# A change to a kernel

A Trainium2 kernel in raw Bass. Each change is traced through the code before it is run; then its result is given, and at the end why.

## The inputs

From the reference program:

~~~python
kernel_name = 'mk_gnn_resnorm_d1_gnn_r8_35aaa1'
_drawn_inputs = setup_inputs
def setup_inputs(seed: int=0):
    np.random.seed(seed)
    _w = jnp.asarray
    def _rec_inputs():
        import jax
        import jax.numpy as jnp
        _gk = jax.random.key(seed)
        x = -0.0005121 + 1.001 * jax.random.normal(jax.random.fold_in(_gk, 1), (6250, 64), jnp.float32)
        src = jax.random.randint(jax.random.fold_in(_gk, 2), (200000,), 0, 6250, jnp.int32)
        dst = jax.random.randint(jax.random.fold_in(_gk, 3), (200000,), 0, 6250, jnp.int32)
        _o = jnp.argsort(dst, stable=True)
        src = src[_o]
        dst = dst[_o]
        edge_attr_64 = -9.77346e-05 + 0.999888 * jax.random.normal(jax.random.fold_in(_gk, 12), (200000, 64), jnp.float32)
        return (x, src, dst, edge_attr_64)
    x, src, dst, edge_attr_64 = _rec_inputs()
    def _L0_gnn_setup():
        import jax, jax.numpy as jnp
        import numpy as np
        N_NODES = 6250
        N_EDGES = 100000
        D_EDGE = 64
        D_NODE = 64
        D_IN = 2 * D_EDGE + D_NODE
        D_HID = 256
        D_OUT = 64
        key = jax.random.key(seed)
        ks = jax.random.split(key, 6)
        node_feat = jax.random.normal(ks[0], (N_NODES, D_NODE), dtype=jnp.float32)
        edge_feat = jax.random.normal(ks[1], (N_EDGES, D_EDGE), dtype=jnp.float32)
        senders = jax.random.randint(ks[2], (N_EDGES,), 0, N_NODES, dtype=jnp.int32)
        receivers = jax.random.randint(ks[3], (N_EDGES,), 0, N_NODES, dtype=jnp.int32)
        W1 = jax.random.normal(ks[4], (D_IN, D_HID), dtype=jnp.float32) * (1.0 / np.sqrt(D_IN))
        b1 = jnp.zeros((D_HID,), dtype=jnp.float32)
        W2 = jax.random.normal(ks[5], (D_HID, D_OUT), dtype=jnp.float32) * (1.0 / np.sqrt(D_HID))
        b2 = jnp.zeros((D_OUT,), dtype=jnp.float32)
        return {'node_feat': node_feat, 'edge_feat': edge_feat, 'senders': senders, 'receivers': receivers, 'W1': W1, 'b1': b1, 'W2': W2, 'b2': b2}
    _L0_gnn_all = _L0_gnn_setup()
    _L0_gnn_in = {k: v for k, v in _L0_gnn_all.items() if k in ('W1', 'b1', 'W2', 'b2')}
    del _L0_gnn_all
    return {'x': x, 'src': src, 'dst': dst, 'edge_attr_64': edge_attr_64, 'L0_gnn_W1': _L0_gnn_in['W1'], 'L0_gnn_b1': _L0_gnn_in['b1'], 'L0_gnn_W2': _L0_gnn_in['W2'], 'L0_gnn_b2': _L0_gnn_in['b2']}
def setup_inputs(seed=0):
    import zlib
    import numpy as np
    out = dict(_drawn_inputs(seed))
    spreads = {'L0_gnn_b1': (0.0, 0.355), 'L0_gnn_b2': (0.0, 0.281)}
    factors = {}
    for name, (base, spread) in spreads.items():
        noise = np.random.default_rng([zlib.crc32(name.encode()), seed]).standard_normal(out[name].shape)
        drawn = base * np.exp(spread * noise) if base else spread * noise
        out[name] = jnp.asarray(drawn.astype(out[name].dtype))
    for name, factor in factors.items():
        out[name] = (out[name] * factor).astype(out[name].dtype)
    return out
~~~

## The kernel

This version passes the check below. Parts that the changes do not touch are left out, as marked.

~~~python
from contextlib import ExitStack
import concourse.bass as bass
from concourse import mybir
from concourse.alu_op_type import AluOpType as ALU
N_NODES = 6250
N_EDGES = 200000
D = 64
D_HID = 256
P = 128
EPS = 1e-05
COLS = 16
QUAD = 4
QUADS = COLS // QUAD
CHUNK = P * COLS
# ... lines 15 to 17 left out
HALF = COLS // HALVES
# ... lines 19 to 32 left out
GT = 4
assert NT % (2 * GT) == 0
FIRST = 2
MINIS = 3
# ... lines 37 to 41 left out
SLOT_GROUPS = -(-N_NODES // GROUP_NODES)
NODE_PAIRS = SLOT_GROUPS // 2
# ... lines 44 to 50 left out
ALL_TILES = NODE_PAIRS * TILES
# ... lines 52 to 59 left out
SLOT_W = 3 * D + 2
# ... lines 61 to 73 left out
assert NODE_PAIRS % 2 == 1 and SLOT_GROUPS * GROUP_NODES <= TABLE_ROWS
# ... lines 75 to 77 left out
def build(nc, x, src, dst, edges, w1, b1, w2, b2, consts, out):
# ... lines 79 to 86 left out
    slot_tab = nc.dram_tensor("slot_tiles", (NODE_PAIRS, P, TILES * SLOT_W), bf16, kind="Internal").ap()
    in_tab = nc.dram_tensor("in_table", (TABLE_ROWS, D), fp32, kind="Internal").ap()
    with ExitStack() as ctx:
        def sb(name, shape, dt=fp32):
            return ctx.enter_context(nc.sbuf_tensor(name, shape, dt))
        def ps(name, shape):
            return ctx.enter_context(nc.psum_tensor(name, shape, fp32))
        def sem(name):
            return ctx.enter_context(nc.semaphore(name))
        cst = sb("cst", [P, 3 * P + 4 + SLOT_COLS + NODE_PAIRS + SLOT_GROUPS])
        ident = cst[:, 0:P]
# ... lines 98 to 103 left out
        pair_first = cst[:, 3 * P + 3 + SLOT_COLS:3 * P + 3 + SLOT_COLS + NODE_PAIRS]
        group_slot = cst[:, 3 * P + 3 + SLOT_COLS + NODE_PAIRS:3 * P + 3 + SLOT_COLS + NODE_PAIRS + SLOT_GROUPS]
        minus_limit = cst[:, 3 * P + 3 + SLOT_COLS + NODE_PAIRS + SLOT_GROUPS:]
        iota_h = sb("iota_h", [P, SLOT_COLS], fp16)
        above_bf = sb("above_bf", [P, P], bf16)
        nothing = sb("nothing", [P, 6 * D], bf16)
# ... lines 110 to 128 left out
        win_at = sb("win_at", [1, 1 + N_CHUNKS, HALVES], i32)
        shift = sb("shift", [P, 1])
        flag_i = sb("flag_i", [P, 1], i32)
        feat = [sb(f"feat{b}", [P, COLS, D]) for b in range(2)]
        rest = sb("rest", [P, COLS, D])
        parts_flat = [sb(f"parts{b}", [P, COLS * (1 + SLOT_W)], bf16) for b in range(2)]
        parts = [flat[:, :].rearrange("p (c w) -> p c w", c=COLS) for flat in parts_flat]
        same = [sb(f"same{b}", [P, QUAD, P], bf16) for b in range(2)]
        hot_flat = [sb(f"onehot{b}", [P, COLS * WINDOW], bf16) for b in range(2)]
        onehot = [flat[:, :].rearrange("p (a n w) -> p a n w", n=WINDOW, w=2) for flat in hot_flat]
        iota_twice = sb("iota_twice", [P, WINDOW, 2], bf16)
        payload = [sb(f"payload{b}", [P, COLS, D]) for b in range(2)]
        again_sign = [sb(f"again_sign{b}", [P, COLS]) for b in range(2)]
# ... lines 142 to 148 stand in the diff
        b2s = sb("b2s", [P, 1])
        stats = sb("stats", [P, GT, 6])
        mv = sb("mv", [P, GT, 2])
        var_eps = sb("var_eps", [P, GT])
        minus_half = sb("minus_half", [P, GT])
        in_now = sb("in_now", [P, D])
        rstd = sb("rstd", [P, GT])
        with ExitStack() as early:
            def sb_early(name, shape, dt=fp32):
                return early.enter_context(nc.sbuf_tensor(name, shape, dt))
            rows_i1 = sb_early("rows_i1", [N_CHUNKS, CHUNK], i32)
            share_f = sb_early("share_f", [P, MINI, TILES])
            node_i = sb_early("node_i", [P, MINI, TILES], i32)
# ... lines 162 to 176 left out
        with ExitStack() as middle:
            def sb_middle(name, shape, dt=fp32):
                return middle.enter_context(nc.sbuf_tensor(name, shape, dt))
            with ExitStack() as sharing:
                to_slot = [sharing.enter_context(nc.sbuf_tensor(f"to_slot{m}", [P, MINI, SLOT_COLS], bf16)) for m in range(MINIS)]
                slots_out = [sharing.enter_context(nc.sbuf_tensor(f"slots_out{b}", [P, NODE_PAIRS, MINIS, SLOT_W], bf16))
                             for b in range(2)]
            to_node = sb_middle("to_node", [P, OH_BUFS, HOT], bf16)
            apart = sb_middle("apart", [P, APARTS, HOT], bf16)
            slot_rel = [sb_middle(f"slot_rel{r}", [P, PART_TILES]) for r in range(RING)]
            halves_sum = [sb_middle(f"halves_sum{k}", [P, HOT]) for k in range(4)]
            used = (OH_BUFS + APARTS) * HOT // 2 + RING * PART_TILES + 4 * HOT
            sb_middle("end_sharing", [P, MINIS * MINI * SLOT_COLS // 2 + NODE_PAIRS * MINIS * SLOT_W - used])
# ... lines 190 to 199 stand in the diff
        sb("room", [P, CHUNK + 2 * MINI * TILES + (3 * MINI * RANKS + MINI * BATCH_TILES + 2 * RANKS) // 2
                    + max(3 * CHUNK, (MINI + 1) * RANKS // 2)])
        psum = ps("psum", [P, 8, 512])
        bank = [psum[:, n, :] for n in range(8)]
        ps_nodes = bank[0]
        ps_pay = bank[1]
# ... lines 206 to 212 stand in the diff
        s_row = [sem(f"s_row{n}") for n in range(2)]
        s_w = sem("s_w")
        s_x = sem("s_x")
        s_xz = sem("s_xz")
        s_share_f = sem("s_share_f")
        RANK_PIECES = [(a, min(512, RANKS - a)) for a in range(0, RANKS, 512)]
        ps_totals = bank[2][0:BATCH_TILES, 0:2 * BATCHES_OF_RANKS * SLOT_GROUPS]
        ps_over = bank[2][:, 2 * BATCHES_OF_RANKS * SLOT_GROUPS:2 * BATCHES_OF_RANKS * SLOT_GROUPS + 2]
        s_first = sem("s_first")
        s_totals = sem("s_totals")
        s_one = sem("s_one")
        s_zero = sem("s_zero")
        s_pad = sem("s_pad")
# ... lines 226 to 259 left out
        s_slot_in = [sem(f"s_slot_in{r}") for r in range(RING)]
        s_slot_rel = sem("s_slot_rel")
        s_to_node = sem("s_to_node")
        s_tile = sem("s_tile")
        s_to_node_act = sem("s_to_node_act")
        s_apart = sem("s_apart")
        s_flush = sem("s_flush")
        s_fold = sem("s_fold")
        s_folded = sem("s_folded")
        s_reload = sem("s_reload")
        s_ina = sem("s_ina")
        s_agg = sem("s_agg")
# ... lines 272 to 280 stand in the diff
        s_y = sem("s_y")
        s_half = sem("s_half")
        s_yT = sem("s_yT")
        s_yTs = sem("s_yTs")
        s_st = sem("s_st")
        s_ag = sem("s_ag")
        s_mv = sem("s_mv")
        s_rs = sem("s_rs")
        s_ln = sem("s_ln")
        s_out = sem("s_out")
        PRE_WIDE = 6
        PRE_EARLY = 13
# ... lines 293 to 298 left out
        class Mode:
            def __init__(self, n, cols=COLS, window=False, share=False, sums=False, only=0):
                self.n, self.cols, self.window, self.share, self.sums, self.only = n, cols, window, share, sums, only
                self.quads = [(QUAD * q, min(QUAD, cols - QUAD * q)) for q in range(-(-cols // QUAD))]
# ... lines 303 to 340 left out
        def sums_before(mode, u):
            for g in range(NODE_PAIRS - 1):
# ... lines 343 to 346 left out
        ROUNDS = -(-NODE_PAIRS // 2)
# ... lines 348 to 371 left out
        def tiles_of(t, g, lead=0):
            if isinstance(g, int) and g == GROUPS:
                return t[lead + NT * P:lead + (NT + 1) * P, :]
            return t[bass.ds(g * (GT * P) + lead, GT * P), :].rearrange("(p t) d -> p (t d)", t=GT)
        def tiles_in(g):
            return 1 if isinstance(g, int) and g == GROUPS else GT
        def tile_cols(t, g, n):
            return t[:, bass.ds(g * GT, n), :]
        def all_groups(e, group):
            for g in range(GROUPS + 1):
                group(g, g % 2)
        @block.sync
        def _(e):
# ... lines 385 to 392 left out
            def load_chunk(d, b, pads=1):
                at, parts_of = d * CHUNK, (P, P)
# ... lines 395 to 397 left out
                for h, n in enumerate(parts_of):
                    e.dma_start(feat[b][0:n, h * HALF:(h + 1) * HALF, :],
                                edges[bass.ds(at + h * HALF_EDGES, n * HALF), :].rearrange(
# ... lines 401 to 406 left out
            def step(c, i, b, mode, at):
                if not (isinstance(c, int) and c + 2 >= N_CHUNKS):
                    e.wait_ge(s_rest, c + 3)
                    load_chunk(c + 2, b)
                if mode.share:
                    e.wait_ge(s_slot_ev, CHUNK_ROUNDS * (at + 1) + BANKS)
                    e.dma_start(slot_tab[:, :, bass.ds(at * (MINIS * SLOT_W), MINIS * SLOT_W)].rearrange("g p w -> p g w"),
                                slots_out[b][:, :, :, :].rearrange("p g m w -> p g (m w)")).then_inc(s_slot_out[b], 16)
                if mode is SUMMING:
                    for k in range(RING, PARTS * NODE_PAIRS):
                        if SUM_FROM[at] < first_tile(k - RING + 1) <= SUM_FROM[at + 1]:
                            e.wait_ge(s_tile, first_tile(k - RING + 1) + OH_BUFS)
                            load_part(k // PARTS, k % PARTS)
            for b in range(2):
# ... lines 421 to 428 stand in the diff
            with nc.allow_non_contiguous_dma(reason="64 biases, twice"):
                for h in range(2):
                    e.dma_start(b2s[D * h:D * (h + 1), :], b2.rearrange("(n a) -> n a", a=1)).then_inc(s_w, 16)
            def first_pieces(i):
                assert PART_FROM[RING] <= MINIS * 2 * (SHARE_PAIRS // 2)
                if i == 0:
                    for b in range(2):
                        e.wait_ge(s_slot_out[b], 16 * (SHARE_PAIRS // 2 + 1))
                for k in (2 * i, 2 * i + 1):
                    p, z = divmod(k, PIECES)
                    lo, hi = PART_FROM[p:p + 2]
                    a, z = (lo + (hi - lo) * (z + y) // PIECES for y in range(2))
# ... lines 441 to 446 left out
            e.dma_start(xs[:, 0:NT, :].rearrange("p (g t) d -> p g (t d)", t=GT),
                        x[0:NT * P, :].rearrange("(g p t) d -> p g (t d)", p=P, t=GT)).then_inc(s_x, 16)
            e.dma_start(xs[0:REST, NT, :], x[NT * P:, :]).then_inc(s_x, 16)
            summing_loop(e, step)
            def load_table(g, b, k, s):
                n = tiles_in(g)
                e.dma_start(tabs[b][:, k, 0:n * D], tiles_of(out_tab, g, k * TABLE_ROWS)).then_inc(s, 16)
# ... lines 454 to 485 left out
            def group(g, b):
                if g + 2 <= GROUPS:
                    e.wait_ge(s_sum, g + 1)
# ... lines 489 to 491 left out
        def _(e):
            e.sem_inc(s_free, 1)
            e.memset(aggT[:, :], 0.0).then_inc(s_wadd, 1)
# ... lines 495 to 502 left out
            def add_chunk(c, i, b, mode, at):
                e.wait_ge(s_tgt, c + 1)
                for t in range(mode.cols):
                    if t % QUAD == 0:
                        e.wait_ge(s_ev, quad_no(c, mode) + t // QUAD + 3)
                    at = bass.IndirectOffsetOnAxis(ap=target[b][:, t:t + 1], axis=0)
                    if mode.window:
# ... lines 510 to 513 left out
                        e.indirect_dma_start(out_tab, at, payload[b][:, t, :], None,
                                             element_offset=k * TABLE_ROWS * D, compute_op=ALU.add).then_inc(s_tab[k], 16)
                    else:
                        e.wait_ge(s_in, 16 * (COLS * (c - N_CHUNKS) + t + 1))
                        e.nop(nofuse=True)
                        e.indirect_dma_start(in_tab if mode is BY_DST else out_tab, at, payload[b][:, t, :], None,
                                             compute_op=ALU.add).then_inc(s_in, 16)
                    if t == QUAD - 1:
                        e.sem_inc(s_free, 1)
            def add_pair(i, mode, at):
                for b in range(2):
                    add_chunk(2 * i + b, i, b, mode, at)
# ... lines 526 to 542 left out
            def group(g, b):
                e.wait_ge(s_ag, g + 1)
                e.tensor_tensor(rstd[:, 0:tiles_in(g)], var_eps[:, 0:tiles_in(g)], minus_half[:, 0:tiles_in(g)],
                                ALU.pow).then_inc(s_rs, 1)
                e.wait_ge(s_ln, g + 1)
                if g == GROUPS:
                    e.dma_start(out[NT * P:N_NODES, :], xs[0:REST, NT, :]).then_inc(s_out, 16)
                else:
                    e.dma_start(tiles_of(out, g), tile_cols(xs, g, GT).rearrange("p r d -> p (r d)")).then_inc(s_out, 16)
            all_groups(e, group)
            e.wait_ge(s_out, 16 * (GROUPS + 1))
        @block.scalar
        def _(e):
# ... lines 556 to 558 left out
            def code_rows(n, q):
                code, own = quad_rows(n, q)
                e.activation(code, own, ACT.Copy, bias=float(CODE)).then_inc(s_rows_code[n], 1)
            for n in range(2):
                e.wait_ge(s_row[n], 64)
                e.activation(rows_f[n][:, :], rows_i[n][:, :], ACT.Copy).then_inc(s_f[n], 1)
                if n == 0:
                    code_rows(0, 0)
            for w, (n, a, z) in enumerate(TBATCH):
                e.wait_ge(s_tp, w + 1)
                e.activation(cols_f[n][:, :, a:z].rearrange("p c j -> p j c"),
                             bank[w % 4][:, 0:(z - a) * N_CHUNKS].rearrange("p (j c) -> p j c", c=N_CHUNKS),
                             ACT.Copy).then_inc(s_te, 1)
            def split_hi(i, c, b):
                e.wait_ge(s_feat[b], 32 * (i + 1))
                e.wait_ge(s_quad, QUADS * c + 1)
                e.activation(parts[b][:, :, 1:1 + D], feat[b][:, :, :], ACT.Copy).then_inc(s_hi, 1)
            def put_nodes(s, b):
                e.activation(parts[b][:, SHARE_FROM:COLS, 1 + 3 * D:1 + SLOT_W],
                             share_nodes[:, bass.ds(s, 1), :, :].rearrange("p a k w -> p (a k) w"),
                             ACT.Copy).then_inc(s_nodes_in, 1)
            def split_mid(c, b):
                e.wait_ge(s_rest, c + 3)
                e.activation(parts[b][:, :, 1 + D:1 + 2 * D], rest[:, :, :], ACT.Copy).then_inc(s_mid, 1)
            def slots(i, s, b, rounds):
                for r in rounds:
# ... lines 585 to 588 left out
                    n = min(2, NODE_PAIRS - g)
                    e.activation(slots_out[b][:, g:g + n, m, :],
                                 ps_share[r % BANKS][:, 0:n * SLOT_W].rearrange("p (g w) -> p g w", w=SLOT_W),
                                 ACT.Copy).then_inc(s_slot_ev, 1)
            def chunk(c, i, b, mode, at, ahead=True):
                ahead = ahead and not is_final(c)
                before = sums_before(mode, at)
                if ahead and not mode.share:
                    split_hi(i + b, c + 1, 1 - b)
                for q in range(QUADS):
                    if q < len(mode.quads):
# ... lines 600 to 604 left out
                        e.activation(payload[b][:, t:t + n, :], quad[:, :, 1:D + 1], ACT.Copy)
                        e.activation(again_sign[b][:, t:t + n], quad[:, :, 0], ACT.Sign, bias=minus_limit,
                                     scale=unweight).then_inc(s_ev, 1)
                    if mode.sums:
                        tiles_to_nodes(at, q)
# ... lines 610 to 613 left out
                    if mode.share:
                        if q == 0:
                            split_hi(i + b, c + 1, 1 - b)
                            put_nodes(at + 1, 1 - b)
                        rounds = range(MINIS * q, MINIS * q + MINIS)
                        slots(i, at, b, rounds[:MID_AFTER])
                        if q == 1:
                            split_mid(c + 1, 1 - b)
                        slots(i, at, b, rounds[MID_AFTER:])
            def to_far(g, i):
# ... lines 624 to 628 left out
                e.activation(apart[:, n % APARTS, :], iota_h[:, 0:HOT], ACT.Abs, bias=slot_rel[p % RING][:, k:k + 1],
                             scale=-1.0).then_inc(s_apart, 1)
            def from_far(g, i):
# ... lines 632 to 634 left out
                e.activation(to_node[:, node_buf(g, i), :], apart[:, n % APARTS, :], ACT.Relu, bias=1.0,
                             scale=-1.0).then_inc(s_to_node_act, 1)
            def tiles_to_nodes(u, q):
# ... lines 638 to 642 left out
                for part in range(len(ends) + 1):
# ... lines 644 to 646 left out
                    for k in range(0, len(mine), APARTS):
                        for at in mine[k:k + APARTS]:
                            to_far(*at)
                        for at in mine[k:k + APARTS]:
                            from_far(*at)
            def flush(g):
# ... lines 653 to 656 left out
                for k in range(4):
                    last = e.activation(halves_sum[k][:, :], ps_share[k][:, 0:HOT], ACT.Copy)
                    if k % 2:
                        last.then_inc(s_flush, 1)
            def put_sums(g, h, c):
                e.wait_ge(s_fold, 2 * g + (h + 2))
                e.activation(aggT[D:2 * D, bass.ds(g * PAIR_NODES + GROUP_NODES * h, GROUP_NODES)], ps_fold[c % 2],
                             ACT.Copy).then_inc(s_folded, 1)
# ... lines 665 to 670 left out
            e.activation(share_f[:, :, :].rearrange("p k (c m) -> p k c m", m=MINIS),
                         cols_f[0][:, FIRST:END_SHARE, SHARE_FROM:COLS].rearrange("p c (m k) -> p k c m", m=MINIS),
                         ACT.Copy).then_inc(s_share_f, 1)
# ... lines 674 to 677 left out
            for n in range(BATCHES_OF_RANKS):
                for j, (a, w) in enumerate(RANK_PIECES):
                    e.wait_ge(s_ranks, len(RANK_PIECES) * n + j + 1)
                    e.activation(first_slot[:, :, :].rearrange("p g t -> p (g t)")[:, a:a + w], all_ranks[:, a:a + w],
                                 ACT.Copy).then_inc(s_first, 1)
# ... lines 683 to 686 left out
            flush(NODE_PAIRS - 1)
            e.wait_ge(s_pre, PRE_FLAG)
            again = e.value_load(flag_i[0:1, 0:1], min_val=0, max_val=1)
            with e.If(again > 0):
                prologue(PAIRS)
                with e.Fori(PAIRS, 2 * PAIRS - 1) as i:
                    for b in range(2):
                        chunk(2 * i + b, i, b, BY_DST, None)
                for b in range(2):
                    chunk(4 * PAIRS - 2 + b, 2 * PAIRS - 1, b, BY_DST, None, b == 0)
                prologue(2 * PAIRS)
                with e.Fori(2 * PAIRS, 2 * PAIRS + SHARE_PAIRS - 1) as i:
                    for b in range(2):
                        chunk(2 * i + b, i, b, SHARE_BY_SRC, None)
# ... lines 701 to 720 stand in the diff
                if g >= 2:
                    e.wait_ge(s_yT, g - 1)
                e.activation(yT[b][0:rows, 0:cols], ps_y[b][0:rows, 0:cols],
                             ACT.Identity, bias=b2s[0:rows, :]).then_inc(s_yTs, 1)
            def group(g, b):
# ... lines 726 to 740 stand in the diff
            steps = [0]
            def step(ins):
                steps[0] += 1
                ins.then_inc(s_pre, 1)
                e.wait_ge(s_pre, steps[0])
            e.memset(zeros[:, :, :], 0.0).then_inc(s_zero, 1)
            e.memset(ones[:, :], 1.0).then_inc(s_one, 1)
            e.memset(minus_half[:, :], -0.5)
            step(e.memset(win_at[:, :, :], 0))
            for s, first in ((s_wadd, 1), (s_rest, 2), (s_quad, QUADS + 1),
                             (s_tile, OH_BUFS), (s_slot, CHUNK_ROUNDS), (s_slot_ev, BANKS), (s_flush, 2), (s_fold, 1), (s_folded, 1), (s_to_node_act, 1),
                             (s_slot_out[0], 16), (s_slot_out[1], 16)):
                e.sem_inc(s, first)
            e.wait_ge(s_cst, 16)
            e.tensor_copy(ident_bf[:, :], ident).then_inc(s_one, 1)
# ... lines 756 to 758 left out
            e.tensor_tensor(fold_mat[:, :], ident[:, 0:D], ident[:, D:2 * D], ALU.add)
# ... lines 760 to 767 left out
            e.tensor_scalar(spare_row[:, :], part_no, float(SPARE), None, ALU.add).then_inc(s_one, 1)
            def code_rows(q):
                code, own = quad_rows(0, q)
                e.tensor_scalar(code, own, CODE, None, ALU.add).then_inc(s_rows_rest, 1)
# ... lines 772 to 779 left out
            for h in range(HALVES):
                last = e.tensor_scalar(diag[:, h, :], ident[0:N_CHUNKS, 0:N_CHUNKS], lowest[:, h:h + 1], None, ALU.mult)
# ... lines 782 to 785 left out
            step(e.tensor_scalar(cols_code[0][:, :, :], cols_f[0][:, :, :], float(CODE), None, ALU.add))
            e.wait_ge(s_b, 1)
            lows = HALVES * N_CHUNKS
            step(e.tensor_copy(base[:, :, :].rearrange("p h c -> p (h c)"), bank[7][:, 0:lows]))
            step(e.tensor_copy(win_at[:, 1:, :].rearrange("p c h -> p h c"),
                               bank[7][0:1, 0:lows].rearrange("p (h c) -> p h c", h=HALVES)))
            step(e.tensor_reduce(is_wide[:, :], bank[7][:, lows:lows + HALVES], AX.X, ALU.max))
# ... lines 793 to 795 left out
            for h in range(HALVES):
                cols = slice(HALF * h, HALF * (h + 1))
                last = e.scalar_tensor_tensor(rel[:, :, cols], cols_f[1][:, :, cols], shift[:, 0:1],
                                              base[:, h, :].rearrange("p (c k) -> p c k", k=1).to_broadcast(
                                                  [P, N_CHUNKS, HALF]), ALU.add, ALU.subtract)
# ... lines 801 to 822 left out
            def nodes_of(n):
# ... lines 824 to 827 left out
                high, both = (v[:, :, :].rearrange("p k (c m) -> p k c m", m=MINIS) for v in (node_hi_i, node_i))
                for k in range(MINI // 2 * n, MINI // 2 * (n + 1)):
                    e.tensor_copy(by_chunk[:, k, :, :, 0], high[:, k, :, :])
                    last = e.tensor_tensor(by_chunk[:, k, :, :, 1], both[:, k, :, :], high[:, k, :, :], ALU.subtract)
                step(last)
            def ranks():
                for n in range(BATCHES_OF_RANKS):
# ... lines 835 to 837 left out
                    for k in range(MINI - 1):
                        step(e.tensor_tensor(before[:, k + 1, :, :], before[:, k, :, :], in_group[:, k, :, :], ALU.add))
                    if n > 0:
                        e.wait_ge(s_totals, n)
                    step(e.tensor_tensor(counts[:, :, :], before[:, MINI - 1, :, :], in_group[:, MINI - 1, :, :], ALU.add))
# ... lines 843 to 852 left out
                    step(e.tensor_tensor(place[:, :, :, :].rearrange("p k g t -> p k (g t)"),
                                         before[:, :, :, :].rearrange("p k g t -> p k (g t)"),
                                         first_slot[:, :, :].rearrange("p (a g) t -> p a (g t)", a=1).to_broadcast(
                                             [P, MINI, RANKS]), ALU.add))
                    step(e.tensor_tensor(place[:, :, :, :], place[:, :, :, :], in_group[:, :, :, :], ALU.mult))
                    step(e.tensor_tensor(half_sum, place[:, :, 0:7, :], place[:, :, 7:14, :], ALU.add))
                    step(e.tensor_tensor(quarter_sum, half_sum[:, :, 0:3, :], half_sum[:, :, 3:6, :], ALU.add))
                    e.tensor_tensor(eighth_sum[:, :, 0, :], quarter_sum[:, :, 0, :], quarter_sum[:, :, 1, :], ALU.add)
                    step(e.tensor_tensor(eighth_sum[:, :, 1, :], quarter_sum[:, :, 2, :], half_sum[:, :, 6, :], ALU.add))
                    by_chunk = slot[:, BATCH_CHUNKS * n:BATCH_CHUNKS * (n + 1), :].rearrange("p c (m k) -> p k c m", m=MINIS)
                    eighths = [eighth_sum[:, :, h, :].rearrange("p k (c m) -> p k c m", m=MINIS) for h in range(2)]
                    for k in range(MINI):
                        last = e.tensor_tensor(by_chunk[:, k, :, :], eighths[0][:, k, :, :], eighths[1][:, k, :, :], ALU.add)
                    step(last)
            def flags():
# ... lines 868 to 873 left out
                step(e.tensor_scalar(pair_first, pair_first, shift[:, 0:1], None, ALU.add))
            def split_rest(c, b):
# ... lines 876 to 878 left out
                e.tensor_tensor(rest[:, :, :], feat[b][:, :, :], parts[b][:, :, 1:1 + D],
                                ALU.subtract).then_inc(s_rest, 1)
            def split_lo(c, b):
                e.wait_ge(s_mid, c + 1)
                e.tensor_tensor(parts[b][:, :, 1 + 2 * D:1 + 3 * D], rest[:, :, :],
# ... lines 884 to 889 left out
            def add_window(c, b, ats, h):
# ... lines 891 to 893 left out
                at = ats[h]
                e.tensor_tensor(aggT[0:D, bass.ds(at, WINDOW)], aggT[0:D, bass.ds(at, WINDOW)],
                                ps_win[1 - b][h], ALU.add).then_inc(s_wadd, 1)
# ... lines 897 to 913 left out
            def relative(g, p):
# ... lines 915 to 917 left out
                e.scalar_tensor_tensor(slot_rel[p % RING][:, 0:n], slots_in[p % RING][:, 0:n, 3 * D],
                                       pair_first[:, bass.ds(g, 1)], slots_in[p % RING][:, 0:n, 3 * D + 1],
                                       ALU.subtract, ALU.add).then_inc(s_slot_rel, 1)
            def tiles_to_nodes(tiles):
                for g, i in (divmod(n, TILES) for n in tiles):
# ... lines 923 to 927 left out
                    if i == PART_FROM[p]:
                        if p + 1 < PARTS:
                            relative(g, p + 1)
                        elif g + 1 < NODE_PAIRS:
# ... lines 932 to 939 left out
            def targets(c, b, d, mode):
                e.wait_ge(s_ev, quad_no(c, mode) + len(mode.quads) + 2)
                e.wait_ge(s_free, c + 1)
                n = mode.cols
# ... lines 944 to 1008 left out
            def chunk(c, i, b, mode, at, d=None, ahead=True):
                if mode.share:
                    sharing_chunk(c, i, b, mode, at)
                    return
                d = c if d is None else d
                if mode.sums:
                    summing_chunk(c, i, b, mode, at)
# ... lines 1016 to 1042 left out
            e.memset(xs[96:P, NT, :], 0.0).then_inc(s_xz, 1)
# ... lines 1044 to 1051 left out
            with e.If(again > 0):
                e.tensor_scalar(cols_code[1][:, :, :], cols_f[1][:, :, :], float(CODE), None, ALU.add).then_inc(s_codes, 1)
# ... lines 1054 to 1066 left out
                    c = 2 * (2 * PAIRS + SHARE_PAIRS - 1) + b
                    chunk(c, 0, b, SHARE_BY_SRC, None, c - (2 * N_CHUNKS - FIRST), b == 0)
                e.wait_ge(s_wadd, HALVES * (N_CHUNKS + 1) + 2)
                with e.Fori(0, N_TILES) as i:
                    e.wait_ge(s_inT, i + 1)
                    cols = aggT[0:D, bass.ds(i * P, P)]
                    e.scalar_tensor_tensor(cols, bank[0][0:D, 0:P], is_wide[0:D, 0:1], cols, ALU.mult, ALU.add).then_inc(s_ina, 1)
                e.wait_ge(s_ina, N_TILES + 1)
                e.wait_ge(s_reload, 16 * OUT_TABLES * 2)
            e.wait_ge(s_wadd, HALVES * (N_CHUNKS + 1) + 2)
            e.sem_inc(s_in_ready, 1)
            def sum_tables(g, b):
                n = tiles_in(g)
# ... lines 1080 to 1089 stand in the diff
                if g >= 2:
                    e.wait_ge(s_ln, g - 1)
                if g < GROUPS:
                    back = ps_back[b][:, 0:2 * P].rearrange("p (t h d) -> p h t d", h=2, d=D)
                    mine, own = (v.rearrange("p (h t) d -> p h t d", h=2) for v in (y[b], tile_cols(xs, g, n)))
                    e.tensor_tensor(mine, own, back, ALU.add).then_inc(s_y, 1)
                else:
                    e.tensor_tensor(y[b][:, 0:1, :], tile_cols(xs, g, n),
                                    ps_back[b][:, 0:D].rearrange("p (t d) -> p t d", d=D), ALU.add).then_inc(s_y, 1)
                e.wait_ge(s_y, g + 1)
                for t in range(n):
                    last = e.bn_stats(stats[:, t, :], y[b][:, t, :])
                last.then_inc(s_st, 1)
                e.wait_ge(s_st, g + 1)
                for t in range(n):
                    last = e.bn_aggr(mv[:, t, :], stats[:, t, :])
# ... lines 1106 to 1124 stand in the diff
            for w, (n, a, z) in enumerate(TBATCH):
                if w == 0:
                    e.wait_ge(s_cst, 16)
                if a == 0:
                    e.wait_ge(s_f[n], 1)
                if w >= 4:
                    e.wait_ge(s_te, w - 3)
                for j in range(a, z):
                    last = e.transpose(bank[w % 4][:, (j - a) * N_CHUNKS:(j - a + 1) * N_CHUNKS],
                                       rows_f[n][:, j // HALF * HALF_EDGES + j % HALF:(j // HALF + 1) * HALF_EDGES:HALF], ident[0:N_CHUNKS, 0:N_CHUNKS])
                last.then_inc(s_tp, 1)
            e.wait_ge(s_one, 6)
            e.wait_ge(s_pre, PRE_WIDE)
            lows = HALVES * N_CHUNKS
            e.matmul(bank[7][:, 0:lows], ones[0:N_CHUNKS, :], diag[:, :, :].rearrange("p h c -> p (h c)"), start=True, stop=True)
            e.matmul(bank[7][:, lows:lows + HALVES], ones[0:N_CHUNKS, :], wide[:, :], start=True, stop=True).then_inc(s_b, 1)
            e.wait_ge(s_te, 2 * BATCHES)
            e.wait_ge(s_pre, PRE_EARLY)
            def ranks():
                flat = counts[:, :, :].rearrange("p g t -> p (g t)")
                first_slots = slot_row[:, :, :].rearrange("p g t -> p (g t)")
                for n in range(BATCHES_OF_RANKS):
                    e.wait_ge(s_pre, PRE_GROUPS[n])
                    e.wait_ge(s_first, len(RANK_PIECES) * n)
                    for j, (a, w) in enumerate(RANK_PIECES):
                        e.matmul(bank[4 + j][:, 0:w], above_bf[:, :], flat[:, a:a + w], start=True, stop=False)
                        e.matmul(bank[4 + j][:, 0:w], ones_bf[0:1, :], first_slots[:, a:a + w], start=False,
# ... lines 1152 to 1174 left out
            def slot_round(s, b, r):
# ... lines 1176 to 1181 left out
                for g in range(first, min(first + 2, NODE_PAIRS)):
# ... lines 1183 to 1187 left out
            def sum_tiles(g, i):
# ... lines 1189 to 1192 left out
                both = (i, i + 1)
                for j in both:
# ... lines 1195 to 1199 left out
                def product(j, k, h, bank_no, cols, begin, end):
                    p, rows = part_of(j), halves[h]
                    return e.matmul(ps_share[bank_no + h][cols, 0:HOT],
                                    slots_in[p % RING][rows, j - PART_FROM[p], D * k:D * (k + 1)],
                                    to_node[rows, node_buf(g, j), :], start=begin, stop=end)
                for j in both:
# ... lines 1206 to 1210 left out
                for j in both:
                    cols = slice(D * (j % 2), D * (j % 2 + 1))
                    for h in range(2):
                        last = product(j, 2, h, 2, cols, j < 2, j >= TILES - 2)
                last.then_inc(s_tile, 2)
            def fold(g, h, c):
# ... lines 1217 to 1219 left out
                e.wait_ge(s_folded, 2 * g + (h + 1))
                e.matmul(ps_fold[c % 2], fold_mat[:, :], halves_sum[h][:, :], start=True, stop=False)
                e.matmul(ps_fold[c % 2], fold_mat[:, :], halves_sum[2 + h][:, :], start=False, stop=True).then_inc(s_fold, 1)
            def chunk(c, i, b, mode, at, d=None):
                d = c if d is None else d
                before = sums_before(mode, at)
# ... lines 1226 to 1228 left out
                for q in range(QUADS):
# ... lines 1230 to 1250 left out
                    if mode.share:
                        for r in range(MINIS * q, MINIS * q + MINIS):
                            slot_round(at, b, r)
                    if mode.window:
                        if q == QUADS - 1:
                            if mode.sums and sums_before(mode, at - 1) is not None:
                                e.wait_ge(s_folded, 2 * sums_before(mode, at - 1) + 3)
                            sum_windows(c, b)
                        if mode.sums:
                            for n in unit_tiles(at, q)[::2]:
# ... lines 1261 to 1263 left out
            e.matmul(bank[3][:, 0:WINDOW], nothing[:, 0:P], nothing[:, 0:WINDOW], start=True, stop=True)
# ... lines 1265 to 1271 left out
            again = e.value_load(flag_i[0:1, 0:1], min_val=0, max_val=1)
            with e.If(again > 0):
                e.wait_ge(s_codes, 1)
                e.wait_ge(s_rows_code[1], QUADS)
                with e.Fori(PAIRS, 2 * PAIRS) as i:
                    for b in range(2):
                        chunk(2 * i + b, i, b, BY_DST, None, 2 * i + b - N_CHUNKS)
                with e.Fori(2 * PAIRS, 2 * PAIRS + SHARE_PAIRS) as i:
                    for b in range(2):
                        chunk(2 * i + b, i, b, SHARE_BY_SRC, None, 2 * i + b - (2 * N_CHUNKS - FIRST))
                with e.Fori(0, N_TILES) as i:
                    e.wait_ge(s_inl, 16 * i + 16)
# ... lines 1284 to 1313 stand in the diff
                        last = e.matmul(ps_y[b][D * h:D * (h + 1), 0:cols], w2s[:, m, :], hid[b][:, m, cols * h:cols * (h + 1)],
                                        start=(m == 0), stop=(m == 1))
# ... lines 1316 to 1323 stand in the diff
                else:
                    last = e.transpose(ps_back[b][:, 0:D], yT[b][0:D, 0:P], ident[0:D, 0:D])
# ... lines 1326 to 1349 stand in the diff
    from concourse import bacc
    from concourse.bass_utils import run_bass_kernel_spmd
    part = np.arange(P, dtype=np.float32)[:, None]
    consts = np.concatenate([np.eye(P, dtype=np.float32), np.tile(part.T, (P, 1)),
                             np.exp2(POW - part), np.exp2(part - POW - 3), part, (part < part.T),
                             np.tile(np.arange(SLOT_COLS), (P, 1)),
                             np.arange(NODE_PAIRS)[None, :] * PAIR_NODES + (part >= SLOTS) * GROUP_NODES,
                             np.tile(np.arange(SLOT_GROUPS) * SLOTS, (P, 1)),
                             np.full((P, 1), -2.5 / 8)], axis=1).astype(np.float32)
    inputs = {"x": x, "src": src, "dst": dst, "edge_attr": edge_attr_64, "w1": L0_gnn_W1, "b1": L0_gnn_b1,
              "w2": L0_gnn_W2, "b2": L0_gnn_b2, "consts": consts}
    arrays = {f"in_{k}": np.ascontiguousarray(v) for k, v in inputs.items()}
# ... lines 1362 to 1368 left out
~~~

## The check

Each version is built for the chip and then run in the instruction-level simulator with its race detector on. The run must end, and the outputs must be finite and agree with the reference within bounds. A version can fail by a data race, a semaphore race, a deadlock, NaN or inf, wrong values, a read of memory that it has not written, or a refusal by the build. The simulator fills memory that was never written with NaN and refuses most reads of bytes that still belong to an earlier tile.

## Change 1, to the kernel above

~~~diff
--- before.py
+++ after.py
@@ -142,7 +142,7 @@
         aggT = sb("aggT", [2 * D, TABLE_ROWS])
         target = [sb(f"target{b}", [P, COLS], i32) for b in range(2)]
         w1io = sb("w1io", [P, D_HID])
-        w1xo = sb("w1xo", [P, D_HID])
+        w1xx = sb("w1xx", [P, D_HID])
         fold_mat = sb("fold_mat", [P, D])
         w2s = sb("w2s", [P, 2, D])
         b1s = sb("b1s", [P, 2])
@@ -190,10 +190,10 @@
             slots_in = [sb_middle(f"slots_in{r}", [P, PART_TILES, SLOT_W], bf16) for r in range(RING)]
             xs = sb_middle("xs", [P, N_TILES, D])
         tabs = [feat[b][:, :, :].rearrange("p (k t) d -> p k (t d)", k=OUT_TABLES) for b in range(2)]
-        x_out = [rest[:, 2 * GT * b:2 * GT * (b + 1), :].rearrange("p (t w) d -> p t (w d)", w=2) for b in range(2)]
+        tab_sum = [rest[:, GT * b:GT * (b + 1), :].rearrange("p t d -> p (t d)") for b in range(2)]
         hid = [payload[b][:, :, :].rearrange("p (m t) d -> p m (t d)", m=2) for b in range(2)]
-        xT_both = parts_flat[0][:, 0:4 * GT * P].bitcast(fp32)
-        xT = [xT_both[:, GT * P * b:GT * P * (b + 1)] for b in range(2)]
+        xT_both = parts_flat[0][:, 0:2 * GT * P].bitcast(fp32)
+        xT = [xT_both[:, GT // 2 * P * b:GT // 2 * P * (b + 1)] for b in range(2)]
         yT_both, y_both = (hot_flat[n][:, :].bitcast(fp32) for n in range(2))
         yT = [yT_both[:, 2 * P * b:2 * P * (b + 1)] for b in range(2)]
         y = [y_both[:, GT * D * b:GT * D * (b + 1)].rearrange("p (t d) -> p t d", d=D) for b in range(2)]
@@ -206,7 +206,8 @@
         ps_win = [[bank[2 + b][D * h:D * (h + 1), 0:WINDOW] for h in range(HALVES)] for b in range(2)]
         ps_share = bank[4:8]
         ps_y = bank[2:4]
-        ps_back = bank[6:8]
+        ps_back = [bank[2 + b][:, 2 * P:4 * P] for b in range(2)]
+        ps_hid = [bank[4 + 2 * m:6 + 2 * m] for m in range(2)]
         ps_fold = [bank[n][D:2 * D, 0:HOT] for n in (3, 2)]
         all_ranks = psum[:, 4:8, :].rearrange("p a k -> p (a k)")[:, 0:RANKS]
         s_cst = sem("s_cst")
@@ -272,9 +273,10 @@
         GROUPS = NT // GT
         s_load = [sem(f"s_load{b}") for b in range(2)]
         s_sum = sem("s_sum")
-        s_xg = sem("s_xg")
+        s_added = sem("s_added")
         s_nt = sem("s_nt")
         s_cat = sem("s_cat")
+        s_xt = sem("s_xt")
         s_h = sem("s_h")
         s_relu = sem("s_relu")
         s_o = sem("s_o")
@@ -421,8 +423,8 @@
                 load_chunk(b, b)
             early_chunks(step)
             e.dma_start(w1io[:, :], w1[0:2 * D, :]).then_inc(s_w, 16)
-            e.dma_start(w1xo[0:D, :], w1[2 * D:3 * D, :]).then_inc(s_w, 16)
-            e.dma_start(w1xo[D:2 * D, :], w1[D:2 * D, :]).then_inc(s_w, 16)
+            for h in range(2):
+                e.dma_start(w1xx[D * h:D * (h + 1), :], w1[2 * D:3 * D, :]).then_inc(s_w, 16)
             e.dma_start(w2s[:, :, :], w2.rearrange("(a p) n -> p a n", p=P)).then_inc(s_w, 16)
             with nc.allow_non_contiguous_dma(reason="256 biases, once"):
                 e.dma_start(b1s[:, :], b1.rearrange("(a p) -> p a", p=P)).then_inc(s_w, 16)
@@ -701,20 +703,23 @@
                 for b in range(2):
                     chunk(2 * (2 * PAIRS + SHARE_PAIRS - 1) + b, 2 * PAIRS + SHARE_PAIRS - 1, b, SHARE_BY_SRC, None, b == 0)
             def out_of_transposes(g, b):
-                n = tiles_in(g) * P
-                e.wait_ge(s_nt, g + 1)
+                rows, cols = (P, 2 * P) if g < GROUPS else (D, P)
+                e.wait_ge(s_xt, g + 1)
                 if g >= 2:
                     e.wait_ge(s_h, 2 * g - 2)
-                e.activation(xT[b][:, 0:n], bank[b][:, 0:n], ACT.Copy).then_inc(s_cat, 1)
+                e.activation(xT[b][0:rows, 0:cols], bank[b][0:rows, 0:cols], ACT.Copy).then_inc(s_cat, 1)
             def rectify(g, b):
                 n = tiles_in(g)
                 if g >= 2:
                     e.wait_ge(s_o, g - 1)
                 for m in range(2):
                     e.wait_ge(s_h, 2 * g + m + 1)
-                    e.activation(hid[b][:, m, 0:n * P].rearrange("h (t p) -> h t p", t=n),
-                                 bank[4 + m][:, 0:n * P].rearrange("h (p t) -> h t p", t=n), ACT.Relu,
-                                 bias=b1s[:, m:m + 1]).then_inc(s_relu, 1)
+                    if g < GROUPS:
+                        to = hid[b][:, m, :].rearrange("f (k h p) -> f h k p", h=2, p=P)
+                        both = psum[:, 4 + 2 * m:6 + 2 * m, 0:2 * P].rearrange("f h (p k) -> f h k p", p=P)
+                    else:
+                        to, both = hid[b][:, m, 0:P], ps_hid[m][0][:, 0:P]
+                    e.activation(to, both, ACT.Relu, bias=b1s[:, m:m + 1]).then_inc(s_relu, 1)
             def biased(g, b):
                 rows, cols = (P, 2 * P) if g < GROUPS else (D, P)
                 e.wait_ge(s_o, g + 1)
@@ -726,15 +731,16 @@
                 if g + 1 <= GROUPS:
                     rectify(g + 1, 1 - b)
                 biased(g, b)
-                if g + 2 <= GROUPS:
-                    out_of_transposes(g + 2, b)
+                if g + 3 <= GROUPS:
+                    out_of_transposes(g + 3, 1 - b)
             e.wait_ge(s_w, 16 * W_LOADS)
+            out_of_transposes(0, 0)
             for h in range(2):
                 put_sums(NODE_PAIRS - 1, h, N_CHUNKS)
-            out_of_transposes(0, 0)
+            out_of_transposes(1, 1)
             e.wait_ge(s_agg, 1)
             rectify(0, 0)
-            out_of_transposes(1, 1)
+            out_of_transposes(2, 0)
             all_groups(e, group)
         @block.vector
         def _(e):
@@ -1080,10 +1086,23 @@
                 e.wait_ge(s_load[b], 16 * OUT_TABLES * (g // 2 + 1))
                 e.tensor_tensor(tabs[b][:, 0:2, 0:n * D], tabs[b][:, 0:2, 0:n * D], tabs[b][:, 2:4, 0:n * D],
                                 ALU.add).then_inc(s_half, 1)
-                e.tensor_copy(x_out[b][:, 0:n, 0:D], tile_cols(xs, g, n)).then_inc(s_xg, 1)
                 e.wait_ge(s_half, g + 1)
-                both = [tabs[b][:, k, 0:n * D].rearrange("p (t d) -> p t d", d=D) for k in range(2)]
-                e.tensor_tensor(x_out[b][:, 0:n, D:2 * D], both[0], both[1], ALU.add).then_inc(s_sum, 1)
+                if g >= 2:
+                    e.wait_ge(s_nt, g - 1)
+                e.tensor_tensor(tab_sum[b][:, 0:n * D], tabs[b][:, 0, 0:n * D], tabs[b][:, 1, 0:n * D],
+                                ALU.add).then_inc(s_sum, 1)
+            def add_tables(g, b):
+                e.wait_ge(s_nt, g + 1)
+                e.wait_ge(s_cat, g + 1)
+                if g == 0:
+                    e.wait_ge(s_folded, 2 * NODE_PAIRS + 1)
+                n = tiles_in(g)
+                sides = min(n, 2)
+                cols = n * P // sides
+                for h in range(sides):
+                    at = aggT[D:2 * D, g * (GT * P) + h:g * (GT * P) + n * P:sides]
+                    last = e.tensor_tensor(at, at, bank[b][D * h:D * (h + 1), 2 * P:2 * P + cols], ALU.add)
+                last.then_inc(s_added, 1)
             def group(g, b):
                 n = tiles_in(g)
                 e.wait_ge(s_yT, g + 1)
@@ -1106,19 +1125,20 @@
                 last.then_inc(s_mv, 1)
                 e.wait_ge(s_mv, g + 1)
                 e.tensor_scalar(var_eps[:, 0:n], mv[:, 0:n, 1], EPS, None, ALU.add).then_inc(s_ag, 1)
+                if g + 4 <= GROUPS:
+                    sum_tables(g + 4, b)
                 if g + 3 <= GROUPS:
-                    e.wait_ge(s_nt, g + 2)
-                    sum_tables(g + 3, 1 - b)
+                    add_tables(g + 3, 1 - b)
                 e.wait_ge(s_rs, g + 1)
                 for t in range(n):
                     last = e.tensor_scalar(tile_cols(xs, g, n)[:, t, :], y[b][:, t, :], mv[:, t, 0:1], rstd[:, t:t + 1],
                                            ALU.subtract, ALU.mult)
                 last.then_inc(s_ln, 1)
             e.wait_ge(s_x, 32)
-            for b in range(2):
-                sum_tables(b, b)
-            e.wait_ge(s_nt, 1)
-            sum_tables(2, 0)
+            for g in range(4):
+                sum_tables(g, g % 2)
+                if g < 3:
+                    add_tables(g, g % 2)
             all_groups(e, group)
         @block.tensor
         def _(e):
@@ -1284,30 +1304,51 @@
                     e.wait_ge(s_ina, i + 1)
                     e.nop(nofuse=True)
                     e.transpose(bank[0][0:D, 0:P], in_now[:, :], ident).then_inc(s_inT, 1)
-            def transposes(g, b):
-                e.wait_ge(s_sum, g + 1)
-                e.wait_ge(s_xg, g + 1)
+            def x_turned(g, b):
                 if g >= 2:
                     e.wait_ge(s_cat, g - 1)
+                    e.wait_ge(s_added, g - 1)
                 n = tiles_in(g)
-                for t in range(n):
-                    last = e.transpose(bank[b][:, t:n * P:n], x_out[b][:, t, :], ident)
+                sides, turns = min(n, 2), (n + 1) // 2
+                for k in range(turns):
+                    last = e.transpose(bank[b][0:D * sides, k:turns * P:turns],
+                                       tile_cols(xs, g, n)[:, 2 * k:2 * k + sides, :].rearrange("p t d -> p (t d)"), ident)
+                last.then_inc(s_xt, 1)
+            def sum_turned(g, b):
+                e.wait_ge(s_sum, g + 1)
+                n = tiles_in(g)
+                sides, turns = min(n, 2), (n + 1) // 2
+                for k in range(turns):
+                    last = e.transpose(bank[b][0:D * sides, 2 * P + k:2 * P + turns * P:turns],
+                                       tab_sum[b][:, P * k:P * k + D * sides], ident)
                 last.then_inc(s_nt, 1)
-            def hidden_sums(g, m):
+            def hidden_own(g, b):
+                e.wait_ge(s_cat, g + 1)
+                if g > 0:
+                    e.wait_ge(s_relu, 2 * g)
                 n = tiles_in(g)
-                if g > 0:
-                    e.wait_ge(s_relu, 2 * g + m - 1)
-                e.matmul(bank[4 + m][:, 0:n * P], w1io[:, m * P:(m + 1) * P], aggT[:, g * (GT * P):g * (GT * P) + n * P],
-                         start=True, stop=False)
-            def hidden_own(g, b, m):
+                sides = min(n, 2)
+                cols = n * P // sides
+                for k in range(2):
+                    for h in range(sides):
+                        m = (k + h) % 2
+                        e.matmul(ps_hid[m][h][:, 0:cols], w1xx[D * h:D * (h + 1), m * P:(m + 1) * P],
+                                 xT[b][D * h:D * (h + 1), 0:cols], start=True, stop=False)
+            def hidden_sums(g):
+                e.wait_ge(s_added, g + 1)
                 n = tiles_in(g)
-                e.wait_ge(s_cat, g + 1)
-                e.matmul(bank[4 + m][:, 0:n * P], w1xo[:, m * P:(m + 1) * P], xT[b][:, 0:n * P],
-                         start=False, stop=True).then_inc(s_h, 1)
+                sides = min(n, 2)
+                cols = n * P // sides
+                for m in range(2):
+                    for h in range(sides):
+                        last = e.matmul(ps_hid[m][h][:, 0:cols], w1io[:, m * P:(m + 1) * P],
+                                        aggT[:, g * (GT * P) + h:g * (GT * P) + n * P:sides], start=False, stop=True)
+                    last.then_inc(s_h, 1)
             def outputs(g, b):
                 e.wait_ge(s_relu, 2 * g + 2)
                 if g >= 2:
                     e.wait_ge(s_yTs, g - 1)
+                    e.wait_ge(s_y, g - 1)
                 sides, cols = (2, 2 * P) if g < GROUPS else (1, P)
                 for m in range(2):
                     for h in range(sides):
@@ -1316,8 +1357,6 @@
                 last.then_inc(s_o, 1)
             def back(g, b):
                 e.wait_ge(s_yTs, g + 1)
-                if g >= 2:
-                    e.wait_ge(s_y, g - 1)
                 if g < GROUPS:
                     for t in range(2):
                         last = e.transpose(ps_back[b][:, P * t:P * (t + 1)], yT[b][:, P * t:P * (t + 1)], ident)
@@ -1326,24 +1365,28 @@
                 last.then_inc(s_yT, 1)
             def group(g, b):
                 if g + 1 <= GROUPS:
-                    for m in range(2):
-                        hidden_sums(g + 1, m)
-                        hidden_own(g + 1, 1 - b, m)
+                    hidden_own(g + 1, 1 - b)
+                    hidden_sums(g + 1)
+                if g == 0:
+                    x_turned(2, 0)
+                    sum_turned(2, 0)
                 outputs(g, b)
-                if g + 2 <= GROUPS:
-                    transposes(g + 2, b)
+                if g + 3 <= GROUPS:
+                    x_turned(g + 3, 1 - b)
+                    sum_turned(g + 3, 1 - b)
                 back(g, b)
             e.wait_ge(s_in_ready, 1)
             e.wait_ge(s_w, 16 * W_LOADS)
+            e.wait_ge(s_x, 32)
+            for b in range(2):
+                x_turned(b, b)
             e.wait_ge(s_flush, 2 * NODE_PAIRS + 2)
             for m in range(2):
                 fold(NODE_PAIRS - 1, m, N_CHUNKS)
-                hidden_sums(0, m)
-            transposes(0, 0)
-            transposes(1, 1)
-            for m in range(2):
-                hidden_own(0, 0, m)
-            e.wait_ge(s_folded, 2 * NODE_PAIRS + 1)
+            hidden_own(0, 0)
+            for b in range(2):
+                sum_turned(b, b)
+            hidden_sums(0)
             all_groups(e, group)
 def kernel(x, src, dst, edge_attr_64, L0_gnn_W1, L0_gnn_b1, L0_gnn_W2, L0_gnn_b2):
     import numpy as np
~~~

### Trace

1. Hunks in order.
- `w1xo` becomes `w1xx`, same shape.
- `x_out` (in `rest`) becomes `tab_sum`, 256 fp32 per buffer. `xT` shrinks to 256 columns per buffer.
- `ps_back` moves from banks 6 and 7 to columns 256:512 of banks 2 and 3, beside `ps_y`. `ps_hid[m][h]` names banks 4, 5 and 6, 7.
- `s_xg` goes; `s_added` and `s_xt` come.
- The sync loads put w1[128:192] on both halves of `w1xx`.
- ScalarE: `out_of_transposes` waits on `s_xt` and copies 256 columns; `rectify` reads two banks; copies run three groups ahead.
- VectorE: `sum_tables` writes `tab_sum`; the new `add_tables` adds PSUM columns 256:512 of bank[b] into `aggT[D:2D]`.
- TensorE: `transposes` splits into `x_turned` (columns 0:256 of bank[b]) and `sum_turned` (columns 256:512); the hidden matmuls are rearranged and the `s_y` wait moves to `outputs`.

2. Weights. The old loads on `s_w` were w1io, two w1xo, w2s, b1s and two b2s, seven in all. The new ones are also seven, so `16 * W_LOADS` still fits. The table sums formerly met w1[64:128] through `w1xo[D:2D]`. Now they are added to `aggT[D:2D]`, whose weights in `w1io` are the same rows. The algebra holds.

3. Do the column orders agree? For g=0, n=4 gives sides=2 and turns=2. Turn k reads tiles 2k and 2k+1, writing tile 2k on partitions 0:64 and tile 2k+1 on 64:128, at columns k, k+2, and so on. Column c=2p+k on side h is node 4p+2k+h = 2c+h. `aggT[..., g*512+h : g*512+512 : 2]` has node 2c+h at column c. `rectify` splits c into (p k) and stores (k h p), so tile 2k+h lands at its old place. At g=12, n=1, sides=1 and columns 0:128 are plain. Values agree.

4. Operands. `hidden_own` pairs `w1xx[64:128]` with `xT[64:128]`, so the starts match. Its four products go to banks 4, 7, 6 and 5, so different row tiles never share a bank, and each `start=True` clears only its own bank. `hidden_sums` then accumulates with `start=False` in each. In `add_tables` one input is in SBUF and one in PSUM, within the one-PSUM-input rule. `aggT` spans `TABLE_ROWS`, and the last columns used are 6144:6272.

5. Who writes `xs` before TensorE reads it? Both DMAs increment `s_x`, and TensorE waits 32. Rows 106:128 of tile 48 come from `e.memset(xs[96:P, NT, :], 0.0)`; the sync wait on `s_xz` is in left-out lines. The later overwrite of `xs` waits `s_yT` g+1, which follows `x_turned(g)` in TensorE program order, and MATMULs complete in that order.

6. Early use of banks 0 and 1 by `x_turned(0)` and `(1)`. `s_in_ready` comes from VectorE after its last chunk; `targets` waits for that chunk's `s_ev` counts, so the payload reads by ScalarE are finished where the printed lines show it. Banks 4 to 7 are first overwritten after `s_flush` reaches its full count.

7. Can it deadlock? Start: `x_turned(0)` lets `s_cat`=1, then the folds let `s_folded` reach 2*NODE_PAIRS+1. `sum_tables(0)`, then `sum_turned(0)`, `add_tables(0)` and `s_added`=1. `sum_tables(1)` gives `s_sum`=2 and `sum_turned(1)` follows. `hidden_sums(0)` gives `s_h`=2 and `rectify(0)` gives `s_relu`=2. `hidden_own(1)` has `s_cat`=2 because `out_of_transposes(1,1)` stands before `rectify(0)`. Middle, g=5: TensorE wants `s_added` 7, from `add_tables(6)` in VectorE group 3, and `s_sum` 9, from `sum_tables(8)` in group 4. Last: g=9 starts group 12, and g=10 starts none. No cycle appears; the source of `s_agg` is left out.

8. Buffer reuse. `tab_sum[b]` waits `s_nt` g-1, so group g-2 was transposed. `xT[b]` waits `s_h` 2g-2, so group g-2 is finished. `put_sums` against `add_tables(0)` is closed by the `s_folded` wait, and later groups follow on VectorE.

9. Banks 2 and 3, now shared by `ps_y` and `ps_back`. `back(g)` writes after `s_yTs` g+1, when ScalarE has finished reading `ps_y`. `outputs(g)` waits `s_yTs` g-1 and `s_y` g-1, so both readers of group g-2 are finished. Closed at bank level.

10. Banks 0 and 1, shared by the x and table halves. `x_turned(g)` waits `s_cat` and `s_added` g-1, so both readers of g-2 are out. `add_tables` waits `s_cat` g+1, keeping VectorE and ScalarE apart. Is `sum_turned(g)`'s write kept apart from ScalarE's copy of the same group? Its only wait is `e.wait_ge(s_sum, g + 1)`. ScalarE is released by `e.wait_ge(s_xt, g + 1)`, raised by `x_turned(g)` just before.

11. Group 3 by hand: in TensorE group 0, `x_turned(3, 1)` raises `s_xt` to 4, then `sum_turned(3, 1)` writes bank 1 columns 256:512 once `s_sum` is 4. That value comes from `sum_tables(3)`, whose preceding waits reach only `s_cat` 3, through `add_tables(2)`. ScalarE, after `biased(0)`, reads bank 1 columns 0:256 for group 3 and only then raises `s_cat` to 4. Neither access waits for the other. The same holds for group 1: `s_sum` 2 implies `put_sums` finished, but not `out_of_transposes(1, 1)`, which comes after it. Group 0 alone is safe, since `hidden_own(0, 0)` waits `s_cat` 1 before `sum_turned(0)`.

12. Do disjoint columns save it? The Trainium skill's PSUM page says a TensorE write and a ScalarE read in one bank and quadrant collide even at disjoint columns, and that the guard must be by bank and quadrant. Both accesses cover partitions 0:128, hence all four quadrants. Timing might separate them in some groups, but no semaphore does.

13. Weighing: layout, weights, buffer reuse and progress all hold. The fault is the unordered pair `sum_turned(g)` writing and `out_of_transposes(g)` reading bank[g % 2], for group 1 and for nearly every group from 2 on. The forecast is a data race of the PSUM bank kind. The remaining doubt is whether the detector objects to disjoint columns when the two do not overlap in time.

Verdict before the run: it fails with a data race (chance of passing: 36 in 100).

### Result

The version failed with a data race.

~~~text
PsumBankConflict: PSUM bank conflict (core 0): PE WRITE(psum) and the earlier Activation READ(psum) both use PSUM bank 1, partitions 0-31, and nothing orders them: the earlier instruction is Activation instruction #2143 and engine PE is only synchronized with Activation instructions through #2142.
Prior Instruction I-5483 : ACT Activation wait:S[s_xt]>=2 out=[dt.float32@parts0_set+256:[[1560, 128], [1, 256]]] in=[dt.float32@psum_set+512:[[4096, 128], [1, 256]], 0, 1, 0] func=ActivationFunctionType.Copy  update:S[s_cat]++1
Current Instruction I-25769 :  PE Matmult wait:S[s_sum]>=2 out=[dt.float32@psum_set+768:[[4096, 128], [2, 128]]] in=[dt.float32@cst_set:[[1305, 128], [1, 128]], dt.float32@rest_set+256:[[1024, 128], [1, 128]]] start_tensor_calc=True stop_tensor_calc=True is_transpose=True tile_size=(128, 128) tile_position=(0, 0) 
~~~

## Trying a fix

Steps 10 to 12 found this fault. `I-25769`, waiting `s_sum>=2` and writing `psum_set+768`, is `sum_turned(1)`; `I-5483`, waiting `s_xt>=2` and reading `psum_set+512`, is `out_of_transposes(1, 1)`. Its `s_cat` increment must release the write, for every group.

~~~diff
--- before.py
+++ after.py
@@ -1316,4 +1316,5 @@
                 last.then_inc(s_xt, 1)
             def sum_turned(g, b):
+                e.wait_ge(s_cat, g + 1)
                 e.wait_ge(s_sum, g + 1)
                 n = tiles_in(g)
~~~

`s_cat` at g+1 means that ScalarE has finished its copy before TensorE writes that bank again. The new risk is a deadlock. For group g+3 the copy needs `s_xt` g+4, `s_h` 2g+4 and, through `biased(g)`, `s_o` g+1; TensorE raises all three before `sum_turned(g + 3)`. Groups 0 to 2 also progress. The remaining doubt is a second conflict hidden behind the first, in early use of the banks or in left-out lines. Chance of passing: 85 in 100.

The patched version passed the check.

The run confirms that the pair is ordered and that the new wait does not deadlock; the patched version was not run on a chip. The patch cures the fault for groups 1 to 12. In group 0 the wait adds nothing, as `hidden_own(0, 0)` already waited. It gives up the overlap of ScalarE's copy with `sum_turned`. In `add_tables`, the `s_cat` wait is now implied by `s_nt`.

## Why change 1 failed

The deciding rule is the Trainium skill's PSUM page: guard by bank and quadrant, not by address.

Before the change, `transposes(g, b)` wrote its whole part of the bank under one semaphore. ScalarE waited for `s_nt` g+1, after the last write, and `hidden_own` waited for `s_cat` before TensorE used that bank again.

A chip would be harmed if the two overlap: that page measured a collision even on disjoint columns, with status 1004 and wrong read data. This kernel on a chip: not run.

The trace in hindsight. The forecast of a data race was right. Steps 10 to 12 decided it.

Step 13 is loose: "nearly every group from 2 on". Recounted, every group from 1 to 12 lacks the wait, as step 11's "Group 0 alone is safe" implies; the run reported group 1 and did not test the later ones separately.

Step 12's "Both accesses cover partitions 0:128" fails for group 12, where `rows` is `D` and one side is transposed, so both cover 0:64.

The first run settles the open doubt: the checker objects to disjoint columns, and it looks for missing order. Steps 5, 6 and 7 leaned partly on left-out lines (the `s_xz` wait, the chunk code, the source of `s_agg`); the patched version passed with them as they stand.

To carry over. When a change lets TensorE fill one PSUM bank in two parts, each with its own semaphore, check that a semaphore orders the second write and the other engine's read of the first part, in either direction, wherever the two share a quadrant, since disjoint columns do not separate them.
